# A change to a kernel

A Trainium2 kernel in raw Bass. Each change is traced through the code before it is run; then its result is given, and at the end why.

## The inputs

From the reference program:

~~~python
kernel_name = 'mk_seq_postln_d1_jaxref_r8_e93d8a'
~~~

The reference program's inputs, by name, type and shape:

~~~text
L0_attn_x: float32 [2, 2048, 128]
L0_attn_W_in: float32 [128, 512]
L0_attn_conv_w: float32 [256, 1, 4]
L0_attn_conv_b: float32 [256]
L0_attn_W_x: float32 [256, 33]
L0_attn_A_log: float32 [256, 16]
L0_attn_D_param: float32 [256]
L0_attn_dt_bias: float32 [256]
L0_attn_W_out: float32 [256, 128]
L0_ffn_w_gate: float32 [352, 128]
L0_ffn_w_up: float32 [352, 128]
L0_ffn_w_down: float32 [128, 352]
~~~

## The kernel

This version passes the check below.

~~~python
from contextlib import ExitStack
import concourse.bass as bass
from concourse import mybir
F32 = mybir.dt.float32
BF16 = mybir.dt.bfloat16
I32 = mybir.dt.int32
ALU = mybir.AluOpType
ACT = mybir.ActivationFunctionType
AX_X = mybir.AxisListType.X
P = 128
T = 512
TT = T // P
DM = 128
NH = 2
DI = NH * P
NS = 16
NTAP = 4
HALO = NTAP - 1
FI = 352
FJ = -(-FI // P)
FP = FJ * P
QB = 16
XBLK = TT * DM // QB
HBLK = TT * FI // QB
WCOLS = 2 * FP + FI
EPS = 1e-5
EXPONENT = 0x7F800000
HALF_BIT = 0x00400000
MAGIC = float(2 ** 22)
SHRINK = 1.0 + 2.0 ** -22
N_DECAY, N_DRIVE, N_H, N_CROW, N_PROD = 4, 4, 4, 4, 4
VEC_STATES = (13, 15)
PAIRED = (2, 8)
LOOK = 2
LAG = 2
WARM_UP = 18
WARM_UP_MORE = 5
HID_STEPS = (1, 2, 3, 4, 5, 6, 7, 10)
HID_PLACES = ((3, 0), (3, 1), (3, 2), (4, 0), (4, 1), (4, 2), (5, 0), (8, 0))
X1_PLACES = ((10, 2), (10, 2), (10, 2), (10, 2), (11, 0), (11, 1), (11, 2), (12, 2))
WEIGHT_PLACES = ((5, 0), (5, 1), (5, 2), (6, 0), (6, 2), (7, 0), (7, 2), (8, 0), (8, 2), (9, 2))
NORM1_PLACES = ((6, 1), (6, 2), (7, 0))
NORM2_PLACES = ((12, 2), (12, 2), (12, 2))
KEEP_LAG = 3
class Chunk:
    def __init__(self, block, side):
        self.block, self.side = block, side
        self.i = block * 2 + side
    def next(self):
        return Chunk(self.block, 1) if self.side == 0 else Chunk(self.block + 1, 0)
    def prev(self):
        return Chunk(self.block - 1, 1) if self.side == 0 else Chunk(self.block, 0)
def is_chunk(c, i):
    return isinstance(c.i, int) and c.i == i
def due(count):
    return not isinstance(count, int) or count > 0
def mamba_ffn_program(nc, x, W_in, conv_w, conv_b, W_x, A_log, D_param, dt_bias, W_out,
                      w_gate, w_up, w_down, eye, selector, out):
    n_seq, seq_len, _ = x.shape
    n_chunks = n_seq * seq_len // T
    assert n_seq == 2 and seq_len % T == 0 and n_chunks % 2 == 0
    ctx = ExitStack()
    with ctx:
        def sb(name, shape, dt=F32):
            return ctx.enter_context(nc.sbuf_tensor(name, shape, dt))
        def bank(name):
            return ctx.enter_context(nc.psum_tensor(name, [P, T], F32))
        def sem(name):
            return ctx.enter_context(nc.semaphore(name))
        ident = sb("ident", [P, P])
        sel = sb("sel", [3 * 2 * NS, 2 * NS, P], BF16)
        w_in = sb("w_in", [P, 2 * DI])
        taps_bc = sb("taps_bc", [P, DI, NTAP])
        w_conv = sb("w_conv", [P, NTAP, DI])
        conv_bias = sb("conv_bias", [P, NH])
        w_x = sb("w_x", [P, NH, 2 * NS + 1])
        w_dt = sb("w_dt", [P, NH, P])
        a_neg = sb("a_neg", [P, NH, NS])
        d_skip = sb("d_skip", [P, NH])
        dt_b = sb("dt_b", [P, NH])
        w_out = sb("w_out", [P, NH, DM])
        gate_t = sb("gate_t", [P, FP])
        up_t = sb("up_t", [P, FP])
        down_t = sb("down_t", [P, FJ, DM])
        zeros = sb("zeros", [P, T], BF16)
        minus_half = sb("minus_half", [P, TT])
        eps = sb("eps", [P, TT])
        minus_one = sb("minus_one", [P, TT])
        x_rows = sb("x_rows", [P, 2, TT, DM])
        x_t = sb("x_t", [P, 2, HALO + T])
        xc = sb("xc", [P, 2, NH, T])
        silu_z = sb("silu_z", [P, 2, NH, T])
        bc_rest = sb("bc_rest", [2 * NS, T])
        bc_mid = sb("bc_mid", [2 * NS, T], BF16)
        bc_parts = sb("bc_parts", [3 * 2 * NS, 2, T], BF16)
        dt_in = sb("dt_in", [P, NH, T])
        dt_e = sb("dt_e", [P, NH, T])
        dt = sb("dt", [P, 2, NH, T])
        u = sb("u", [P, 2, NH, T])
        decay = sb("decay", [P, N_DECAY, NH, T])
        drive = sb("drive", [P, N_DRIVE, NH, T])
        h = sb("h", [P, N_H, NH, T])
        c_row = sb("c_row", [P, N_CROW, T])
        prod = sb("prod", [P, N_PROD, NH, T])
        state = sb("state", [P, 2, NH, NS])
        y_gated = sb("y_gated", [P, NH, T])
        x_res = sb("x_res", [P, TT, DM])
        s1_rows = sb("s1_rows", [P, TT, DM])
        s2_rows = sb("s2_rows", [P, TT, DM])
        stats = sb("stats", [P, TT, 6])
        wait_carrier = sb("wait_carrier", [P, 1])
        mean_var = sb("mean_var", [P, 2, TT, 2])
        minus_mean = sb("minus_mean", [P, 2, TT])
        rstd = sb("rstd", [P, 2, TT])
        shift = sb("shift", [P, 2, TT])
        x1 = sb("x1", [P, 2, TT, DM])
        q_scale = sb("q_scale", [P, HBLK])
        q_inv = sb("q_inv", [P, HBLK])
        q_n = sb("q_n", [P, TT * FI])
        q_m = sb("q_m", [P, TT * FI])
        x1_q = sb("x1_q", [P, TT, DM])
        x1_qt = sb("x1_qt", [P, T])
        gate = sb("gate", [P, TT, FI])
        hid = sb("hid", [P, TT, FI])
        w_raw = gate[:, :, :].rearrange("p t f -> p (t f)")[:, 0:WCOLS]
        w_quant = hid[:, :, :].rearrange("p t f -> p (t f)")[:, 0:3 * FP]
        hid_q = sb("hid_q", [P, TT, FP])
        hid_qt = sb("hid_qt", [P, FJ, T])
        out_rows = sb("out_rows", [P, TT, DM])
        b_bank = [bank(f"b_bank{i}") for i in range(2)]
        c_bank = bank("c_bank")
        y_bank = [bank(f"y_bank{i}") for i in range(NH)]
        w_bank = [bank(f"w_bank{i}") for i in range(3)]
        loaded = sem("loaded")
        loaded_ffn = sem("loaded_ffn")
        zeros_ready = sem("zeros_ready")
        ws_pool = sem("ws_pool")
        ws_vec = sem("ws_vec")
        ws_act = sem("ws_act")
        ws_pe = sem("ws_pe")
        x_in = [sem(f"x_in{i}") for i in range(2)]
        x_turned = sem("x_turned")
        halo_moved = sem("halo_moved")
        xt_ready = sem("xt_ready")
        conv_done = sem("conv_done")
        xc_ready = sem("xc_ready")
        z_done = sem("z_done")
        z_ready = sem("z_ready")
        bc_done = sem("bc_done")
        bc_hi = sem("bc_hi")
        bc_r1 = sem("bc_r1")
        bc_mi = sem("bc_mi")
        bc_ready = sem("bc_ready")
        r_done = sem("r_done")
        v_ready = sem("v_ready")
        sp_abs = sem("sp_abs")
        sp_exp = sem("sp_exp")
        sp_ln = sem("sp_ln")
        dt_ready = sem("dt_ready")
        u_ready = sem("u_ready")
        b_rep = sem("b_rep")
        c_rep = sem("c_rep")
        c_ready = sem("c_ready")
        decay_ready = sem("decay_ready")
        drive_ready = sem("drive_ready")
        h_ready = sem("h_ready")
        state_kept = sem("state_kept")
        pool_prod = sem("pool_prod")
        vec_prod = sem("vec_prod")
        paired = sem("paired")
        summed = sem("summed")
        skip_ready = sem("skip_ready")
        y_out = sem("y_out")
        y_ready = sem("y_ready")
        xr_in = sem("xr_in")
        o_done = sem("o_done")
        res1 = sem("res1")
        bn1 = sem("bn1")
        mv1 = sem("mv1")
        var1 = sem("var1")
        mean1 = sem("mean1")
        rstd1 = sem("rstd1")
        shift1 = sem("shift1")
        x1_ready = sem("x1_ready")
        qx = sem("qx")
        qx_turned = sem("qx_turned")
        qxt_ready = sem("qxt_ready")
        gate_done = sem("gate_done")
        up_done = sem("up_done")
        gate_ready = sem("gate_ready")
        hid_ready = sem("hid_ready")
        qh = sem("qh")
        qh_turned = sem("qh_turned")
        qht_ready = sem("qht_ready")
        down_done = sem("down_done")
        res2 = sem("res2")
        bn2 = sem("bn2")
        mv2 = sem("mv2")
        var2 = sem("var2")
        mean2 = sem("mean2")
        rstd2 = sem("rstd2")
        shift2 = sem("shift2")
        rows_ready = sem("rows_ready")
        stored = sem("stored")
        def steps(c, s):
            return c.i * NS + (s + 1)
        def by_vector(c, s):
            return is_chunk(c, n_chunks - 1) and s in VEC_STATES
        def pool_prods(c, s):
            return c.i * NS + sum(not by_vector(c, t) for t in range(s + 1))
        def vec_prods(c, s):
            return sum(by_vector(c, t) for t in range(s + 1))
        def pairs(c, s):
            return c.i * len(PAIRED) + sum(t <= s for t in PAIRED)
        def back(c, s, n):
            s -= n
            while s < 0:
                c, s = c.prev(), s + NS
            if isinstance(c.i, int) and c.i < 0:
                return None
            return c, s
        def ahead(c, s, n):
            s += n
            while s >= NS:
                c, s = c.next(), s - NS
            return c, s
        up_bank = (w_bank[1], w_bank[2], w_bank[0], w_bank[1])
        gate_bank = (w_bank[0], w_bank[1], w_bank[2], w_bank[0])
        turn_qh_bank = (w_bank[2],) * FJ
        conv_bank = z_bank = (w_bank[0], w_bank[1])
        bc_bank, r_bank, turn_x_bank, turn_qx_bank = w_bank[0], w_bank[1], w_bank[2], w_bank[2]
        out_bank, down_bank = w_bank[2], w_bank[0]
        last_turn_qh_bank = (b_bank[0], b_bank[1], c_bank)
        last_down_bank = y_bank[1]
        def run(eng, body, tail):
            half = n_chunks // 2
            body(Chunk(-1, 1), True, False, False, False)
            body(Chunk(0, 0), True, True, False, False)
            body(Chunk(0, 1), True, True, True, False)
            body(Chunk(1, 0), True, True, True, True)
            with eng.Fori(1, half - 1, 1) as j:
                body(Chunk(j, 1), True, True, True, True)
                body(Chunk(j + 1, 0), True, True, True, True)
            body(Chunk(half - 1, 1), False, True, True, True)
            tail(Chunk(half - 1, 1), Chunk(half - 1, 0))
        n_loads, n_loads_ffn = 8, 7
        block = ctx.enter_context(nc.Block())
        @block.sync
        def _(sp):
            def load(dst, src, slow=False, to=loaded):
                sp.dma_start(dst, src, allow_slow_non_contiguous=slow).then_inc(to, 16)
            def load_rows(k):
                if due(k.i - 1):
                    sp.wait_ge(x_turned, k.i - 1)
                sp.dma_start(x_rows[:, k.side], rows_of(x, k)).then_inc(x_in[k.side], 16)
            def store(k):
                sp.wait_ge(rows_ready, k.i + 1)
                sp.dma_start(rows_of(out, k), out_rows[:, :, :]).then_inc(stored, 16)
            def rows_of(t, k):
                return t[k.side, bass.ds(k.block * T, T), :].rearrange("(t p) d -> p t d", p=P)
            load_rows(Chunk(0, 0))
            load(ident[:, :], eye)
            load(taps_bc[:, :, :], conv_w.rearrange("d o k -> o d k").broadcast_to([P, DI, NTAP]))
            load(w_in[:, :], W_in)
            load(conv_bias[:, :], conv_b.rearrange("(h p) -> p h", p=P), slow=True)
            load(w_x[:, :, :], W_x.rearrange("(h p) n -> p h n", p=P))
            load(dt_b[:, :], dt_bias.rearrange("(h p) -> p h", p=P), slow=True)
            load(a_neg[:, :, :], A_log.rearrange("(h p) n -> p h n", p=P))
            load(sel[:, :, :], selector)
            load_rows(Chunk(0, 1))
            load(d_skip[:, :], D_param.rearrange("(h p) -> p h", p=P), slow=True, to=loaded_ffn)
            load(w_out[:, :, :], W_out.rearrange("(h p) n -> p h n", p=P), to=loaded_ffn)
            load(w_raw[:, 2 * FP:WCOLS], w_down, to=loaded_ffn)
            sp.wait_ge(ws_pool, 5)
            full = FI // P * P
            for n, w in enumerate((w_gate, w_up)):
                load(w_raw[:, n * FP:n * FP + full].rearrange("p (j d) -> p j d", d=DM),
                     w[0:full, :].rearrange("(j p) d -> p j d", p=P), to=loaded_ffn)
                load(w_raw[0:FI - full, n * FP + full:(n + 1) * FP], w[full:FI, :], to=loaded_ffn)
            def body(c, A, B, C, D):
                n, m, q = c.next(), c.prev(), c.prev().prev()
                if A and due(n.i - 1):
                    load_rows(n)
                if C:
                    if due(m.i):
                        sp.wait_ge(res1, m.i)
                    sp.dma_start(x_res[:, :, :], rows_of(x, m)).then_inc(xr_in, 16)
                if D and not is_chunk(q, 0):
                    store(q.prev())
            def tail(m, q):
                sp.wait_ge(res1, m.i)
                sp.dma_start(x_res[:, :, :], rows_of(x, m)).then_inc(xr_in, 16)
                store(q.prev())
                store(q)
                store(m)
            run(sp, body, tail)
            sp.wait_ge(stored, 16 * (n_chunks + 1))
        @block.tensor
        def _(pe):
            mm, turn = nc.tensor.matmul, nc.tensor.transpose
            def warm_up(n_products):
                for _ in range(n_products):
                    mm(w_bank[0][:, :], zeros[:, 0:P], zeros[:, :], start=True, stop=True)
            pe.wait_ge(zeros_ready, 1)
            warm_up(WARM_UP)
            pe.wait_ge(loaded, 16 * n_loads)
            def turn_weights():
                pe.wait_ge(ws_vec, SETUP_Q)
                pe.wait_ge(xt_ready, 2)
                pe.wait_ge(v_ready, 2)
                pe.wait_ge(bc_r1, 2)
                for n in range(3):
                    for j in range(FJ):
                        last = turn(w_bank[n][:, j * P:(j + 1) * P],
                                    w_quant[:, (n * FJ + j) * P:(n * FJ + j + 1) * P], ident[:, :])
                    last.then_inc(ws_pe, 1)
            def turn_x(k):
                if due(k.i):
                    pe.wait_ge(xt_ready, k.i)
                if due(k.i - 2):
                    pe.wait_ge(hid_ready, (k.i - 3) * TT + 2)
                pe.wait_ge(x_in[k.side], (k.block + 1) * 16)
                for t in range(TT):
                    last = turn(turn_x_bank[:, t * P:(t + 1) * P], x_rows[:, k.side, t], ident[:, :])
                last.then_inc(x_turned, 1)
            def conv(k, half, first):
                if first == 0 and due(k.i):
                    if half == 0:
                        pe.wait_ge(bc_r1, k.i)
                    else:
                        pe.wait_ge(v_ready, k.i)
                if first == 0 and due(k.i - 2):
                    pe.wait_ge(hid_ready, (k.i - 3) * TT + 3 + half)
                pe.wait_ge(xt_ready, k.i + 1)
                if is_chunk(k, 0) and half == 0 and first == 0:
                    pe.wait_ge(ws_vec, SETUP_0)
                for tap in range(first, first + 2):
                    last = mm(conv_bank[half][:, :], w_conv[:, tap, half * P:(half + 1) * P],
                              x_t[:, k.side, tap:tap + T], start=tap == 0, stop=tap == NTAP - 1)
                if first + 2 == NTAP:
                    last.then_inc(conv_done, 1)
            def z(k, half):
                pe.wait_ge(xc_ready, k.i * NH + half + 1)
                mm(z_bank[half][:, :], w_in[:, DI + half * P:DI + (half + 1) * P], x_t[:, k.side, HALO:HALO + T],
                   start=True, stop=True).then_inc(z_done, 1)
            def bc(k):
                pe.wait_ge(xc_ready, (k.i + 1) * NH)
                pe.wait_ge(z_ready, k.i * NH + 1)
                for half in range(NH):
                    last = mm(bc_bank[0:2 * NS, :], w_x[:, half, 0:2 * NS], xc[:, k.side, half],
                              start=half == 0, stop=half == NH - 1)
                last.then_inc(bc_done, 1)
            def r(k):
                pe.wait_ge(xc_ready, (k.i + 1) * NH)
                pe.wait_ge(z_ready, (k.i + 1) * NH)
                if is_chunk(k, 0):
                    pe.wait_ge(ws_pool, 1)
                for half in range(NH):
                    last = mm(r_bank[:, :], w_dt[:, half], xc[:, k.side, half], start=half == 0, stop=half == NH - 1)
                last.then_inc(r_done, 1)
            def rows(c, s):
                if s == 0:
                    pe.wait_ge(bc_ready, c.i + 1)
                if p := back(c, s, 2):
                    pe.wait_ge(drive_ready, steps(*p))
                mm(b_bank[s % 2][:, :], sel[:, s], bc_parts[:, c.side], start=True, stop=True).then_inc(b_rep, 1)
                if p := back(c, s, 1):
                    pe.wait_ge(c_ready, steps(*p))
                mm(c_bank[:, :], sel[:, NS + s], bc_parts[:, c.side], start=True, stop=True).then_inc(c_rep, 1)
            def add(c, s):
                if s + 1 in PAIRED:
                    return
                if s == 0 and due(c.i):
                    pe.wait_ge(y_out, c.i)
                if s in PAIRED:
                    pe.wait_ge(paired, pairs(c, s))
                elif by_vector(c, s):
                    pe.wait_ge(vec_prod, vec_prods(c, s))
                else:
                    pe.wait_ge(pool_prod, pool_prods(c, s))
                for half in range(NH):
                    last = mm(y_bank[half][:, :], ident[:, :], prod[:, ring_of["prod"](c, s), half],
                              start=s == 0, stop=s == NS - 1)
                last.then_inc(summed, 2 if s in PAIRED else 1)
            def add_skip(c):
                pe.wait_ge(skip_ready, c.i + 1)
                for half in range(NH):
                    mm(y_bank[half][:, :], ident[:, :], y_gated[:, half], start=False, stop=False)
            def out_proj(m, A):
                if A:
                    pe.wait_ge(xt_ready, m.i + 3)
                elif due(m.i):
                    pe.wait_ge(hid_ready, (m.i - 1) * TT + 2)
                pe.wait_ge(y_ready, m.i + 1)
                for t in range(TT):
                    for half in range(NH):
                        last = mm(out_bank[:, t * P:(t + 1) * P], y_gated[:, half, t * P:(t + 1) * P],
                                  w_out[:, half], start=half == 0, stop=half == NH - 1)
                last.then_inc(o_done, 1)
            def turn_qx(m, B):
                if B and due(m.i):
                    pe.wait_ge(qht_ready, m.i * FJ)
                pe.wait_ge(qx, (m.i + 1) * QSTEPS)
                for t in range(TT):
                    last = turn(turn_qx_bank[:, t * P:(t + 1) * P], x1_q[:, t], ident[:, :])
                last.then_inc(qx_turned, 1)
            def gate_proj(m, t):
                mm(gate_bank[t][:, 0:FI], x1_qt[:, t * P:(t + 1) * P], gate_t[:, 0:FI],
                   start=True, stop=True).then_inc(gate_done, 1)
            def up_proj(m, t):
                mm(up_bank[t][:, 0:FI], x1_qt[:, t * P:(t + 1) * P], up_t[:, 0:FI],
                   start=True, stop=True).then_inc(up_done, 1)
            def gate_0_1_2(m, A, B):
                if not B:
                    pe.wait_ge(hid_ready, m.i * TT)
                elif due(m.i):
                    pe.wait_ge(res2, m.i)
                else:
                    pe.wait_ge(bc_r1, m.i + 3)
                if A:
                    pe.wait_ge(v_ready, m.i + 3)
                elif B:
                    pe.wait_ge(hid_ready, m.i * TT)
                pe.wait_ge(qxt_ready, m.i + 1)
                gate_proj(m, 0)
                gate_proj(m, 1)
                gate_proj(m, 2)
            def gate_3_up_0_1(q):
                pe.wait_ge(gate_ready, q.i * TT + 1)
                gate_proj(q, 3)
                pe.wait_ge(gate_ready, q.i * TT + 2)
                up_proj(q, 0)
                pe.wait_ge(gate_ready, q.i * TT + 3)
                up_proj(q, 1)
            def up_2_3(q):
                pe.wait_ge(gate_ready, q.i * TT + 4)
                up_proj(q, 2)
                pe.wait_ge(hid_ready, q.i * TT + 1)
                up_proj(q, 3)
            def turn_qh(q, j, B):
                if B:
                    if j == 0:
                        pe.wait_ge(res1, q.i + 2)
                    else:
                        pe.wait_ge(qht_ready, q.i * FJ + j)
                elif j == 0:
                    pe.wait_ge(drive_ready, n_chunks * NS)
                    pe.wait_ge(c_ready, n_chunks * NS)
                    pe.wait_ge(qht_ready, q.i * FJ)
                pe.wait_ge(qh, (q.i + 1) * QSTEPS)
                bank = (turn_qh_bank if B else last_turn_qh_bank)[j]
                for t in range(TT):
                    last = turn(bank[:, t * P:(t + 1) * P], hid_q[:, t, j * P:(j + 1) * P], ident[:, :])
                last.then_inc(qh_turned, 1)
            def down(q, A, B):
                if A:
                    pe.wait_ge(bc_r1, q.i + 4)
                if not B:
                    pe.wait_ge(y_out, n_chunks)
                    pe.wait_ge(res2, q.i)
                pe.wait_ge(qht_ready, (q.i + 1) * FJ)
                bank = down_bank if B else last_down_bank
                for t in range(TT):
                    for j in range(FJ):
                        last = mm(bank[:, t * P:(t + 1) * P], hid_qt[:, j, t * P:(t + 1) * P], down_t[:, j],
                                  start=j == 0, stop=j == FJ - 1)
                last.then_inc(down_done, 1)
            def body(c, A, B, C, D):
                n, m, q = c.next(), c.prev(), c.prev().prev()
                for s in range(NS):
                    if B:
                        if s == 0 and is_chunk(c, 0):
                            for first in range(LOOK):
                                rows(c, first)
                        if s + LOOK < NS or A:
                            rows(*ahead(c, s, LOOK))
                    if D and s == 0: gate_3_up_0_1(q)
                    if D and s == 1: up_2_3(q)
                    if s == 0 and is_chunk(c, 1): turn_weights()
                    if s == 1 and is_chunk(c, 1):
                        pe.wait_ge(ws_act, 2 + 3)
                    if A and s == 2: turn_x(n)
                    if A and not B and s == 2: warm_up(WARM_UP_MORE)
                    if A and s == 3: conv(n, 0, 0)
                    if A and s == 4: conv(n, 0, 2)
                    if C and s == 5: out_proj(m, A)
                    if A and s == 6: conv(n, 1, 0)
                    if A and s == 7: conv(n, 1, 2)
                    if A and s == 8:
                        z(n, 0)
                        z(n, 1)
                    if A and s == 9: bc(n)
                    if A and s == 10: r(n)
                    if D and s == 8: turn_qh(q, 0, B)
                    if D and s == 9: turn_qh(q, 1, B)
                    if D and s == 10: turn_qh(q, 2, B)
                    if D and s == 11: down(q, A, B)
                    if C and s == 13: turn_qx(m, B)
                    if C and s == 15: gate_0_1_2(m, A, B)
                    if B and s == 14: add_skip(c)
                    p = back(c, s, LAG)
                    if p and B:
                        add(*p)
            def tail(m, q):
                for s in range(NS - LAG, NS):
                    add(m, s)
                gate_3_up_0_1(q)
                up_2_3(q)
                out_proj(m, False)
                turn_qx(m, False)
                gate_0_1_2(m, False, False)
                gate_3_up_0_1(m)
                up_2_3(m)
                for k in (q, m):
                    for j in range(FJ):
                        turn_qh(k, j, False)
                    down(k, False, False)
            run(pe, body, tail)
        @block.scalar
        def _(act):
            fn = nc.scalar.activation
            act.wait_ge(loaded, 16 * n_loads)
            fn(a_neg[:, :, :], a_neg[:, :, :], ACT.Exp).then_inc(ws_act, 1)
            act.wait_ge(ws_act, 1)
            nc.scalar.mul(a_neg[:, :, :], a_neg[:, :, :], -1.0).then_inc(ws_act, 1)
            act.wait_ge(ws_act, 2)
            act.wait_ge(ws_vec, 3)
            def keep_weights():
                act.wait_ge(ws_pe, 3)
                nc.scalar.copy(gate_t[:, :], w_bank[0][:, 0:FP]).then_inc(ws_act, 1)
                nc.scalar.copy(up_t[:, :], w_bank[1][:, 0:FP]).then_inc(ws_act, 1)
                nc.scalar.copy(down_t[:, :, :],
                               w_bank[2][:, 0:FP].rearrange("p (j d) -> p j d", d=DM)).then_inc(ws_act, 1)
            def keep_x(k):
                if due((k.i - 1) * NH):
                    act.wait_ge(conv_done, (k.i - 1) * NH)
                if due((k.i - 1) * NH):
                    act.wait_ge(z_done, (k.i - 1) * NH)
                if due(k.i - 1):
                    act.wait_ge(xt_ready, k.i - 1)
                nc.scalar.copy(x_t[:, k.side, 0:HALO], x_t[:, k.side, T:T + HALO]).then_inc(halo_moved, 1)
                act.wait_ge(halo_moved, k.i + 1)
                act.wait_ge(x_turned, k.i + 1)
                nc.scalar.copy(x_t[:, k.side, HALO:HALO + T], turn_x_bank[:, :]).then_inc(xt_ready, 1)
            def silu_x(k, half):
                act.wait_ge(conv_done, k.i * NH + half + 1)
                if due(k.i - 1):
                    act.wait_ge(skip_ready, k.i - 1)
                    act.wait_ge(u_ready, k.i - 1)
                fn(xc[:, k.side, half], conv_bank[half][:, :], ACT.Silu,
                   bias=conv_bias[:, half:half + 1]).then_inc(xc_ready, 1)
            def silu_of_z(k, half):
                act.wait_ge(z_done, k.i * NH + half + 1)
                if due(k.i - 1):
                    act.wait_ge(y_ready, k.i - 1)
                fn(silu_z[:, k.side, half], z_bank[half][:, :], ACT.Silu).then_inc(z_ready, 1)
            def first_part(k):
                act.wait_ge(bc_done, k.i + 1)
                if not (isinstance(k.i, int) and k.i < 2):
                    if due((k.i - 1) * NS):
                        act.wait_ge(c_rep, (k.i - 1) * NS)
                    if due((k.i - 1) * NS):
                        act.wait_ge(b_rep, (k.i - 1) * NS)
                nc.scalar.copy(bc_parts[0:2 * NS, k.side], bc_bank[0:2 * NS, :]).then_inc(bc_hi, 1)
            def dt_raw(k):
                act.wait_ge(r_done, k.i + 1)
                if due(k.i):
                    act.wait_ge(dt_ready, k.i)
                for half in range(NH):
                    last = fn(dt_in[:, half], r_bank[:, :], ACT.Identity, bias=dt_b[:, half:half + 1])
                last.then_inc(v_ready, 1)
            def second_part(k):
                act.wait_ge(bc_r1, k.i + 1)
                if due(k.i):
                    act.wait_ge(bc_ready, k.i)
                nc.scalar.copy(bc_mid[:, :], bc_rest[:, :]).then_inc(bc_mi, 1)
                nc.scalar.copy(bc_parts[2 * NS:4 * NS, k.side], bc_rest[:, :]).then_inc(bc_mi, 1)
            def softplus(k):
                act.wait_ge(v_ready, k.i + 1)
                fn(dt_e[:, :, :], dt_in[:, :, :], ACT.Abs).then_inc(sp_abs, 1)
                act.wait_ge(sp_abs, k.i + 1)
                fn(dt_e[:, :, :], dt_e[:, :, :], ACT.Exp, scale=-1.0).then_inc(sp_exp, 1)
                act.wait_ge(sp_exp, k.i + 1)
                fn(dt_e[:, :, :], dt_e[:, :, :], ACT.Ln, bias=1.0).then_inc(sp_ln, 1)
            def step(c, s):
                if s == 0:
                    act.wait_ge(dt_ready, c.i + 1)
                if p := back(c, s, N_DECAY):
                    act.wait_ge(h_ready, steps(*p))
                for half in range(NH):
                    last = fn(decay[:, ring_of["decay"](c, s), half], dt[:, c.side, half], ACT.Exp,
                              scale=a_neg[:, half, s:s + 1])
                last.then_inc(decay_ready, 1)
                act.wait_ge(c_rep, steps(c, s))
                if p := back(c, s, N_CROW):
                    if by_vector(*p):
                        act.wait_ge(vec_prod, vec_prods(*p))
                    else:
                        act.wait_ge(pool_prod, pool_prods(*p))
                nc.scalar.copy(c_row[:, ring_of["c_row"](c, s)], c_bank[:, :]).then_inc(c_ready, 1)
            def keep_state(c, s):
                act.wait_ge(h_ready, steps(c, s))
                nc.scalar.copy(state[:, c.side, :, s], h[:, ring_of["h"](c, s), :, T - 1]).then_inc(state_kept, 1)
            def skip(c):
                if due(c.i):
                    act.wait_ge(o_done, c.i)
                for half in range(NH):
                    last = fn(y_gated[:, half], xc[:, c.side, half], ACT.Identity, scale=d_skip[:, half:half + 1])
                last.then_inc(skip_ready, 1)
            def y_from_psum(m):
                act.wait_ge(summed, (m.i + 1) * NS)
                for half in range(NH):
                    last = nc.scalar.copy(y_gated[:, half], y_bank[half][:, :])
                last.then_inc(y_out, 1)
            def silu_gate(m, t):
                act.wait_ge(gate_done, m.i * TT + t + 1)
                if due(m.i * TT):
                    act.wait_ge(hid_ready, m.i * TT)
                fn(gate[:, t], gate_bank[t][:, 0:FI], ACT.Silu).then_inc(gate_ready, 1)
            def keep_qx(m):
                act.wait_ge(qx_turned, m.i + 1)
                if due(m.i * TT):
                    act.wait_ge(up_done, m.i * TT)
                nc.scalar.copy(x1_qt[:, :], turn_qx_bank[:, :]).then_inc(qxt_ready, 1)
            def norm(k, which, rows, dst, shift_sem, free, free_count, done):
                act.wait_ge(shift_sem, k.i + 1)
                if due(free_count):
                    act.wait_ge(free, free_count)
                for t in range(TT):
                    last = fn(dst[:, t], rows[:, t], ACT.Identity, scale=rstd[:, which, t:t + 1],
                              bias=shift[:, which, t:t + 1])
                last.then_inc(done, 1)
            def norm1(k):
                norm(k, 0, s1_rows, x1[:, k.side], shift1, res2, k.i - 1, x1_ready)
            def norm2(k):
                norm(k, 1, s2_rows, out_rows, shift2, stored, (k.i + 1) * 16, rows_ready)
            def keep_qh(q, j, B):
                act.wait_ge(qh_turned, q.i * FJ + j + 1)
                if due(q.i):
                    act.wait_ge(down_done, q.i)
                nc.scalar.copy(hid_qt[:, j], (turn_qh_bank if B else last_turn_qh_bank)[j][:, :]).then_inc(qht_ready, 1)
            def exp_tables():
                nc.scalar.preload_act_table_set("natural_log_exp_and_others")
            exp_tables()
            def body(c, A, B, C, D):
                n, m, q = c.next(), c.prev(), c.prev().prev()
                for s in range(NS):
                    if B:
                        step(c, s)
                        if p := back(c, s, KEEP_LAG):
                            keep_state(*p)
                    if D and s == 1:
                        for t in range(TT):
                            silu_gate(q, t)
                        exp_tables()
                    if D and not is_chunk(q, 0) and s == 2: norm2(q.prev())
                    if C and s == 4: y_from_psum(m)
                    if B and s == 13: skip(c)
                    if s == 2 and is_chunk(c, 1): keep_weights()
                    if A and s == 4: keep_x(n)
                    if A and s == 9:
                        silu_x(n, 0)
                        silu_x(n, 1)
                        silu_of_z(n, 0)
                        silu_of_z(n, 1)
                        exp_tables()
                    if C and s == 10: norm1(m)
                    if D and s == 10: keep_qh(q, 0, B)
                    if A and s == 11:
                        first_part(n)
                    if D and s == 12: keep_qh(q, 2, B)
                    if A and s == 12:
                        dt_raw(n)
                        if not B:
                            second_part(n)
                        softplus(n)
                    if D and s == 11: keep_qh(q, 1, B)
                    if A and B and s == 13: second_part(n)
                    if C and s == 15: keep_qx(m)
            def tail(m, q):
                for t in range(TT):
                    silu_gate(q, t)
                norm2(q.prev())
                y_from_psum(m)
                norm1(m)
                keep_qx(m)
                for t in range(TT):
                    silu_gate(m, t)
                for k in (q, m):
                    for j in range(FJ):
                        keep_qh(k, j, False)
                    norm2(k)
            run(act, body, tail)
        @block.vector
        def _(vec):
            V = nc.vector
            def quantise(step, q, base, src, blocks, dst, spread_n, buffers=(q_n, q_m, q_scale, q_inv)):
                width = blocks * QB
                n_, m_ = buffers[0][:, 0:width], buffers[1][:, 0:width]
                scale, inv = buffers[2][:, 0:blocks], buffers[3][:, 0:blocks]
                by_block = lambda t: t.rearrange("p (b k) -> p b k", k=QB)
                if step > 1:
                    vec.wait_ge(q, base + step - 1)
                if step == 1:
                    V.tensor_reduce(scale, by_block(src), AX_X, ALU.max, apply_absolute_value=True).then_inc(q, 1)
                if step == 2:
                    V.tensor_scalar(scale, scale, 1.0 / 6.0, 1e-12, ALU.mult, ALU.max).then_inc(q, 1)
                if step == 3:
                    V.tensor_scalar(inv, scale, SHRINK, None, ALU.mult).then_inc(q, 1)
                if step == 4:
                    V.reciprocal(inv, inv).then_inc(q, 1)
                if step == 5:
                    V.tensor_tensor(by_block(n_), by_block(src), inv.unsqueeze(2).broadcast_to([P, blocks, QB]),
                                    ALU.mult).then_inc(q, 1)
                if step == 6:
                    V.tensor_scalar(m_.bitcast(I32), n_.bitcast(I32), EXPONENT, HALF_BIT,
                                    ALU.bitwise_and, ALU.bitwise_or).then_inc(q, 1)
                if step == 7:
                    V.tensor_scalar(m_, m_, 1.5, MAGIC, ALU.max, ALU.mult).then_inc(q, 1)
                if step == 8:
                    V.tensor_tensor(n_, n_, m_, ALU.add).then_inc(q, 1)
                if step == 9:
                    V.tensor_tensor(n_, n_, m_, ALU.subtract).then_inc(q, 1)
                if step == 10:
                    V.tensor_tensor(dst, spread_n(n_), shape_scale(scale, blocks, spread_n), ALU.mult).then_inc(q, 1)
            def shape_scale(t, blocks, shape):
                return t[:, 0:blocks].unsqueeze(2).broadcast_to([P, blocks, QB]) if shape is by_blocks else \
                    t[:, 0:blocks].rearrange("p (t b) -> p t b", t=TT).unsqueeze(3).broadcast_to(
                        [P, TT, blocks // TT, QB])
            def by_blocks(t):
                return t.rearrange("p (b k) -> p b k", k=QB)
            def by_tiles(t):
                return t.rearrange("p (t b k) -> p t b k", t=TT, k=QB)
            V.memset(state[:, :, :, :], 0.0).then_inc(ws_vec, 1)
            V.memset(x_t[:, :, T:T + HALO], 0.0).then_inc(ws_vec, 1)
            V.memset(hid_q[:, :, :], 0.0).then_inc(ws_vec, 1)
            vec.wait_ge(loaded, 16 * n_loads)
            for tap in range(NTAP):
                last = V.tensor_tensor(w_conv[:, tap], w_in[:, 0:DI], taps_bc[:, :, tap], ALU.mult)
            last.then_inc(ws_vec, 1)
            assert SETUP_0 == 4
            def quantise_weights(step):
                if step == 1:
                    vec.wait_ge(loaded_ffn, 16 * n_loads_ffn)
                if step == 10:
                    vec.wait_ge(ws_pool, 6)
                quantise(step, ws_vec, SETUP_0, w_raw[:, :], WCOLS // QB, by_blocks(w_quant[:, 0:WCOLS]), by_blocks)
            def quantise_x1(step, m, D, last=False):
                if step == 1:
                    if last:
                        vec.wait_ge(summed, n_chunks * NS)
                    elif D:
                        vec.wait_ge(qh, m.i * QSTEPS)
                    else:
                        vec.wait_ge(ws_vec, SETUP_Q)
                    vec.wait_ge(x1_ready, m.i + 1)
                if step == 10 and due(m.i):
                    vec.wait_ge(qx_turned, m.i)
                quantise(step, qx, m.i * QSTEPS, x1[:, m.side].rearrange("p t d -> p (t d)"), XBLK,
                         by_blocks(x1_q[:, :, :].rearrange("p t d -> p (t d)")), by_blocks,
                         tuple(prod[:, b % N_PROD, b // N_PROD] for b in range(4)) if last else
                         (q_n, q_m, q_scale, q_inv))
            def quantise_hid(step, q, last=False):
                if step == 1 and last:
                    vec.wait_ge(qh, q.i * QSTEPS)
                if step == 1:
                    vec.wait_ge(qx, (q.i + 1) * QSTEPS)
                    vec.wait_ge(hid_ready, (q.i + 1) * TT)
                if step == 10 and due(q.i):
                    vec.wait_ge(qh_turned, q.i * FJ)
                quantise(step, qh, q.i * QSTEPS, hid[:, :, :].rearrange("p t f -> p (t f)"), HBLK,
                         hid_q[:, :, 0:FI].rearrange("p t (b k) -> p t b k", k=QB), by_tiles)
            def drive_step(c, s):
                if s == 0:
                    vec.wait_ge(u_ready, c.i + 1)
                vec.wait_ge(b_rep, steps(c, s))
                if p := back(c, s, N_DRIVE):
                    vec.wait_ge(h_ready, steps(*p))
                row = b_bank[s % 2][:, :].unsqueeze(1).broadcast_to([P, NH, T])
                V.tensor_tensor(drive[:, ring_of["drive"](c, s)], u[:, c.side], row, ALU.mult).then_inc(drive_ready, 1)
            def scan_step(c, s, half):
                if half == 0:
                    vec.wait_ge(decay_ready, steps(c, s))
                    vec.wait_ge(drive_ready, steps(c, s))
                if half == 0 and (p := back(c, s, N_H)):
                    if by_vector(*p):
                        vec.wait_ge(vec_prod, vec_prods(*p))
                    else:
                        vec.wait_ge(pool_prod, pool_prods(*p))
                    vec.wait_ge(state_kept, steps(*p))
                last = V.tensor_tensor_scan(h[:, ring_of["h"](c, s), half], decay[:, ring_of["decay"](c, s), half],
                                            drive[:, ring_of["drive"](c, s), half],
                                            state[:, c.side, half, s:s + 1], ALU.mult, ALU.add)
                if half == NH - 1:
                    last.then_inc(h_ready, 1)
            def weigh(c, s):
                vec.wait_ge(c_ready, steps(c, s))
                vec.wait_ge(h_ready, steps(c, s))
                if p := back(c, s, N_PROD):
                    vec.wait_ge(summed, steps(*p))
                row = c_row[:, ring_of["c_row"](c, s)].unsqueeze(1).broadcast_to([P, NH, T])
                V.tensor_tensor(prod[:, ring_of["prod"](c, s)], h[:, ring_of["h"](c, s)], row,
                                ALU.mult).then_inc(vec_prod, 1)
            def bc_rest1(k):
                vec.wait_ge(bc_done, k.i + 1)
                vec.wait_ge(bc_hi, k.i + 1)
                if due(k.i * 2):
                    vec.wait_ge(bc_mi, k.i * 2)
                V.tensor_tensor(bc_rest[:, :], bc_bank[0:2 * NS, :], bc_parts[0:2 * NS, k.side],
                                ALU.subtract).then_inc(bc_r1, 1)
            def third_part(k):
                vec.wait_ge(bc_mi, (k.i + 1) * 2)
                V.tensor_tensor(bc_parts[4 * NS:6 * NS, k.side], bc_rest[:, :], bc_mid[:, :],
                                ALU.subtract).then_inc(bc_ready, 1)
            def softplus(k):
                vec.wait_ge(sp_ln, k.i + 1)
                if due(k.i - 1):
                    vec.wait_ge(decay_ready, (k.i - 1) * NS)
                V.scalar_tensor_tensor(dt[:, k.side], dt_in[:, :, :], 0.0, dt_e[:, :, :], ALU.max,
                                       ALU.add).then_inc(dt_ready, 1)
            def dt_times_x(k):
                vec.wait_ge(dt_ready, k.i + 1)
                vec.wait_ge(xc_ready, (k.i + 1) * NH)
                V.tensor_tensor(u[:, k.side], dt[:, k.side], xc[:, k.side], ALU.mult).then_inc(u_ready, 1)
            def gate_y(m):
                vec.wait_ge(y_out, m.i + 1)
                vec.wait_ge(z_ready, (m.i + 1) * NH)
                V.tensor_tensor(y_gated[:, :, :], y_gated[:, :, :], silu_z[:, m.side], ALU.mult).then_inc(y_ready, 1)
            def add_rows(k, bank, done, other, rows, rows_read, res):
                vec.wait_ge(done, k.i + 1)
                if due(k.i):
                    vec.wait_ge(rows_read, k.i)
                V.tensor_tensor(rows[:, :, :], bank[:, :].rearrange("p (t d) -> p t d", d=DM),
                                other, ALU.add).then_inc(res, 1)
            def row_stats(k, rows, res, bn):
                vec.wait_ge(res, k.i + 1)
                for t in range(TT):
                    V.bn_stats(stats[:, t], rows[:, t]).then_inc(bn, 1)
            def mean_and_variance(k, which, bn, mv):
                vec.wait_ge(bn, (k.i + 1) * TT)
                V.memset(wait_carrier[:, :], 0.0)
                for t in range(TT):
                    V.bn_aggr(mean_var[:, which, t], stats[:, t]).then_inc(mv, 1)
            def norm1_stats(m, part):
                if part == 0:
                    vec.wait_ge(xr_in, (m.i + 1) * 16)
                    add_rows(m, out_bank, o_done, x_res[:, :, :], s1_rows, x1_ready, res1)
                if part == 1: row_stats(m, s1_rows, res1, bn1)
                if part == 2: mean_and_variance(m, 0, bn1, mv1)
            def norm2_stats(q, part, B):
                if part == 0:
                    add_rows(q, down_bank if B else last_down_bank, down_done, x1[:, q.side], s2_rows, rows_ready, res2)
                if part == 1: row_stats(q, s2_rows, res2, bn2)
                if part == 2: mean_and_variance(q, 1, bn2, mv2)
            def hidden(m, t):
                vec.wait_ge(up_done, m.i * TT + t + 1)
                vec.wait_ge(gate_ready, m.i * TT + t + 1)
                V.tensor_tensor(hid[:, t], gate[:, t], up_bank[t][:, 0:FI], ALU.mult).then_inc(hid_ready, 1)
            def between(c, A, C, D, s, place):
                n, m, q = c.next(), c.prev(), c.prev().prev()
                at = (s, place)
                if D:
                    if at == (1, 2):
                        hidden(q, 0)
                        hidden(q, 1)
                    if at == (2, 2):
                        hidden(q, 2)
                        hidden(q, 3)
                    for step, where in enumerate(HID_PLACES):
                        if at == where: quantise_hid(HID_STEPS[step], q)
                if is_chunk(c, 0):
                    for step, where in enumerate(WEIGHT_PLACES):
                        if at == where: quantise_weights(step + 1)
                if C:
                    for part, where in enumerate(NORM1_PLACES):
                        if at == where: norm1_stats(m, part)
                    for step, where in enumerate(X1_PLACES):
                        if at == where: quantise_x1(HID_STEPS[step], m, D)
                if A:
                    if at == (11, 1): bc_rest1(n)
                    if at == (12, 1): softplus(n)
                    if at == (13, 1): third_part(n)
                if D:
                    for part, where in enumerate(NORM2_PLACES):
                        if at == where: norm2_stats(q, part, True)
            def body(c, A, B, C, D):
                if not B:
                    bc_rest1(c.next())
                    third_part(c.next())
                    softplus(c.next())
                    dt_times_x(c.next())
                    return
                if is_chunk(c, 0):
                    drive_step(c, 0)
                for s in range(NS):
                    if s + 1 < NS or A:
                        drive_step(*ahead(c, s, 1))
                    between(c, A, C, D, s, 0)
                    scan_step(c, s, 0)
                    between(c, A, C, D, s, 1)
                    scan_step(c, s, 1)
                    if by_vector(c, s):
                        weigh(c, s)
                    between(c, A, C, D, s, 2)
            def tail(m, q):
                gate_y(m)
                for t in range(TT):
                    hidden(q, t)
                quantise_hid(1, q)
                for part in range(3):
                    norm1_stats(m, part)
                for step in range(2, 8):
                    quantise_hid(step, q)
                for step in range(1, QSTEPS + 1):
                    quantise_x1(step, m, True, last=True)
                quantise_hid(10, q)
                for t in range(TT):
                    hidden(m, t)
                for step in range(1, 6):
                    quantise_hid(step, m, last=True)
                for part in range(3):
                    norm2_stats(q, part, False)
                for step in range(6, QSTEPS + 1):
                    quantise_hid(step, m)
                for part in range(3):
                    norm2_stats(m, part, False)
            run(vec, body, tail)
        @block.gpsimd
        def _(pool):
            G = nc.gpsimd
            G.memset(zeros[:, :], 0.0).then_inc(zeros_ready, 1)
            pool.wait_ge(loaded, 16 * n_loads)
            for half in range(NH):
                last = G.tensor_copy(w_dt[:, half], w_x[:, half, 2 * NS:2 * NS + 1].broadcast_to([P, P]))
            last.then_inc(ws_pool, 1)
            G.memset(minus_half[:, :], -0.5).then_inc(ws_pool, 1)
            G.memset(minus_one[:, :], -1.0).then_inc(ws_pool, 1)
            G.memset(out_rows[:, :, :], 0.0).then_inc(stored, 16)
            G.memset(eps[:, :], EPS).then_inc(ws_pool, 1)
            G.memset(w_raw[:, 0:2 * FP], 0.0).then_inc(ws_pool, 1)
            G.memset(w_quant[:, WCOLS:], 0.0).then_inc(ws_pool, 1)
            def weigh(c, s):
                pool.wait_ge(c_ready, steps(c, s))
                pool.wait_ge(h_ready, steps(c, s))
                if p := back(c, s, N_PROD):
                    pool.wait_ge(summed, steps(*p))
                row = c_row[:, ring_of["c_row"](c, s)].unsqueeze(1).broadcast_to([P, NH, T])
                G.tensor_tensor(prod[:, ring_of["prod"](c, s)], h[:, ring_of["h"](c, s)], row,
                                ALU.mult).then_inc(pool_prod, 1)
            def pair(c, s):
                pool.wait_ge(pool_prod, pool_prods(c, s))
                total = prod[:, ring_of["prod"](c, s)]
                G.tensor_tensor(total, total, prod[:, ring_of["prod"](c, s - 1)], ALU.add).then_inc(paired, 1)
            def inverse_deviation(k, which, mv, var, mean, rstd_sem, shift_sem, normed):
                if due(k.i):
                    pool.wait_ge(normed, k.i)
                pool.wait_ge(mv, (k.i + 1) * TT)
                G.tensor_tensor(rstd[:, which], mean_var[:, which, :, 1], eps[:, :], ALU.add).then_inc(var, 1)
                G.tensor_tensor(minus_mean[:, which], mean_var[:, which, :, 0], minus_one[:, :],
                                ALU.mult).then_inc(mean, 1)
                pool.wait_ge(var, k.i + 1)
                G.tensor_tensor(rstd[:, which], rstd[:, which], minus_half[:, :], ALU.pow).then_inc(rstd_sem, 1)
                pool.wait_ge(rstd_sem, k.i + 1)
                pool.wait_ge(mean, k.i + 1)
                G.tensor_tensor(shift[:, which], minus_mean[:, which], rstd[:, which], ALU.mult).then_inc(shift_sem, 1)
            def round_up(q, base, blocks):
                n_, m_ = q_n[:, 0:blocks * QB], q_m[:, 0:blocks * QB]
                pool.wait_ge(q, base + 7)
                G.tensor_tensor(n_, n_, m_, ALU.add).then_inc(q, 1)
            def round_down(q, base, blocks):
                n_, m_ = q_n[:, 0:blocks * QB], q_m[:, 0:blocks * QB]
                pool.wait_ge(q, base + 8)
                G.tensor_tensor(n_, n_, m_, ALU.subtract).then_inc(q, 1)
            pool.wait_ge(ws_pool, 6)
            def dt_times_x(k):
                pool.wait_ge(dt_ready, k.i + 1)
                pool.wait_ge(xc_ready, (k.i + 1) * NH)
                if due(k.i - 1):
                    pool.wait_ge(drive_ready, (k.i - 1) * NS)
                G.tensor_tensor(u[:, k.side], dt[:, k.side], xc[:, k.side], ALU.mult).then_inc(u_ready, 1)
            def gate_y(m):
                pool.wait_ge(y_out, m.i + 1)
                pool.wait_ge(z_ready, (m.i + 1) * NH)
                G.tensor_tensor(y_gated[:, :, :], y_gated[:, :, :], silu_z[:, m.side], ALU.mult).then_inc(y_ready, 1)
            def body(c, A, B, C, D):
                n, m, q = c.next(), c.prev(), c.prev().prev()
                for s in range(NS):
                    if B and not by_vector(c, s):
                        weigh(c, s)
                    if B and s in PAIRED:
                        pair(c, s)
                    if C and s == 2: gate_y(m)
                    if B and D and s == 4: round_up(qh, q.i * QSTEPS, HBLK)
                    if B and D and s == 5: round_down(qh, q.i * QSTEPS, HBLK)
                    if C and s == 6: inverse_deviation(m, 0, mv1, var1, mean1, rstd1, shift1, x1_ready)
                    if B and C and s == 10:
                        round_up(qx, m.i * QSTEPS, XBLK)
                        round_down(qx, m.i * QSTEPS, XBLK)
                    if D and s == 12: inverse_deviation(q, 1, mv2, var2, mean2, rstd2, shift2, rows_ready)
                    if A and B and s == 12: dt_times_x(n)
            def tail(m, q):
                inverse_deviation(m, 0, mv1, var1, mean1, rstd1, shift1, x1_ready)
                round_up(qh, q.i * QSTEPS, HBLK)
                round_down(qh, q.i * QSTEPS, HBLK)
                inverse_deviation(q, 1, mv2, var2, mean2, rstd2, shift2, rows_ready)
                inverse_deviation(m, 1, mv2, var2, mean2, rstd2, shift2, rows_ready)
            run(pool, body, tail)
QSTEPS = 10
SETUP_0 = 4
SETUP_Q = SETUP_0 + QSTEPS
RINGS = {"decay": N_DECAY, "drive": N_DRIVE, "h": N_H, "c_row": N_CROW, "prod": N_PROD}
ring_of = {name: (lambda c, s, n=n: s % n) for name, n in RINGS.items()}
_INS = ["L0_attn_x", "L0_attn_W_in", "L0_attn_conv_w", "L0_attn_conv_b", "L0_attn_W_x", "L0_attn_A_log",
        "L0_attn_D_param", "L0_attn_dt_bias", "L0_attn_W_out", "L0_ffn_w_gate", "L0_ffn_w_up", "L0_ffn_w_down"]
def kernel(**inputs):
    import ml_dtypes
    import numpy as np
    from concourse import bacc
    from concourse.bass_utils import run_bass_kernel_spmd
    nc = bacc.Bacc("TRN2", target_bir_lowering=False, num_devices=1)
    arrays, args = {}, []
    def give(name, a):
        arrays[name] = np.ascontiguousarray(a)
        args.append(nc.dram_tensor(name, a.shape, mybir.dt.from_np(a.dtype), kind="ExternalInput").ap())
    for name in _INS:
        give(f"in_{name}", np.asarray(inputs[name]))
    rows = 2 * NS
    give("eye", np.eye(P, dtype=np.float32))
    pick = np.tile(np.eye(rows, dtype=np.float32), (3, 1))
    give("selector", np.repeat(pick[:, :, None], P, axis=2).astype(ml_dtypes.bfloat16))
    shape = inputs["L0_attn_x"].shape
    out = nc.dram_tensor("out", shape, F32, kind="ExternalOutput").ap()
    mamba_ffn_program(nc, *args, out)
    r = run_bass_kernel_spmd(nc, [arrays], core_ids=[0])
    return r.results[0]["out"]
~~~

## The check

Each version is built for the chip and then run in the instruction-level simulator with its race detector on. The run must end, and the outputs must be finite and agree with the reference within bounds. A version can fail by a data race, a semaphore race, a deadlock, NaN or inf, wrong values, a read of memory that it has not written, or a refusal by the build. The simulator fills memory that was never written with NaN and refuses most reads of bytes that still belong to an earlier tile. The race detector takes semaphore waits and drains, with what follows from them, as order. Queue order serves between TensorE's matmuls and transposes, except in the row-tile case below; on another engine it does not order a compute instruction's write after an earlier compute instruction's read, whatever the distance. It also counts as data races, when nothing orders them, two engines on one PSUM bank and 32-partition quadrant, reads included; two matmuls from different row tiles of one tiling mode into one bank and quadrant; and two Pool instructions in which different Q7 cores both read or both write the same 16 partitions, the cores being counted from each operand's start partition. A wait on an engine's compute instruction covers its earlier compute instructions. Most reads of SBUF or PSUM bytes last written under another tensor's name are refused, padding included.

## Change 1, to the kernel above

~~~diff
--- before.py
+++ after.py
@@ -654,7 +654,7 @@
                             silu_gate(q, t)
                         exp_tables()
                     if D and not is_chunk(q, 0) and s == 2: norm2(q.prev())
-                    if C and s == 4: y_from_psum(m)
+                    if C and s == 5: y_from_psum(m)
                     if B and s == 13: skip(c)
                     if s == 2 and is_chunk(c, 1): keep_weights()
                     if A and s == 4: keep_x(n)
~~~

### Trace

1. The diff has one hunk, in the ScalarE `body`. `if C and s == 4: y_from_psum(m)` becomes `s == 5`. It touches `y_bank[0]` and `y_bank[1]` (read), `y_gated` (written), the wait on `summed` and the increment of `y_out`. No shape, index or count changes. On the ScalarE queue the call now follows `keep_x(n)` of s = 4, then `step(c, 5)` and `keep_state(c, 2)`.

2. The users of `y_out` are these.
 - TensorE `add(c, s)`: `if s == 0 and due(c.i): pe.wait_ge(y_out, c.i)`.
 - GpSimd `gate_y(m)`: `pool.wait_ge(y_out, m.i + 1)`.
 - VectorE `gate_y` in the tail.
 - TensorE `down` when not B: `pe.wait_ge(y_out, n_chunks)`.

 The only increment is in `y_from_psum`. The first call is in `body(Chunk(0, 1), True, True, True, False)`, so c.i = 1 and m.i = 0.

3. Operands: `y_from_psum` still copies fp32 from two PSUM banks to SBUF on ScalarE, which may read PSUM. Its wait, `summed >= (m.i + 1) * NS` = 16, is unchanged. The adds of chunk 0 end with (0, 14) and (0, 15), which TensorE issues at s = 0 and s = 1 of chunk 1 through `back(c, s, LAG)` with LAG = 2. They precede everything below, so this wait can be met.

4. Question: what does TensorE need before it can pass `add(1, 0)`, and where does that add stand? By hand for c.i = 1:
 - s = 0: `rows(*ahead(c, 0, 2))` = rows(1, 2), then turn_weights, then add(0, 14).
 - s = 1: rows(1, 3), the `ws_act` wait for 5, then add(0, 15).
 - s = 2: rows(1, 4), turn_x(2), then add(1, 0). `s + 1 in PAIRED` is 1 in (2, 8), false, so the add is not skipped. It waits `y_out >= 1`.
 - s = 3: rows(1, 5) comes only after that add.

 At the wait, TensorE has issued `c_rep` increments up to step (1, 4), a total of 16 + 5 = 21.

5. The `ws_act >= 5` wait at TensorE s = 1 could be suspected of shifting too. `keep_weights` on ScalarE is at s = 2, after step(1, 2), which needs `c_rep >= 19`. rows(1, 2) supplies it at TensorE s = 0. The wait sits far ahead of the moved call and is unaffected.

6. ScalarE for c.i = 1: step(1, 3) needs `c_rep >= 20`, from rows(1, 3), and step(1, 4) needs `c_rep >= 21`, from rows(1, 4). Both are issued before add(1, 0). In the version before the change, `y_from_psum(0)` came right here and raised `y_out` to 1.

7. Now `keep_x(2)` comes next. It waits `conv_done >= 2`, `z_done >= 2`, `xt_ready >= 1`, its own `halo_moved`, and `x_turned >= 3`. turn_x(2) is issued at TensorE s = 2 ahead of the add, so `x_turned` reaches 3. Its own waits are `xt_ready >= 2` and the x_in load, with `due(0)` false for `hid_ready`. `keep_x(2)` therefore completes.

8. Then comes step(1, 5). The decay half waits for `h_ready` of (1, 1), which VectorE can reach. After it comes `act.wait_ge(c_rep, steps(c, s))`, with steps(1, 5) = 16 + 6 = 22. The 22nd `c_rep` increment is in rows(1, 5), on TensorE at s = 3, behind add(1, 0), which waits `y_out >= 1`. The `y_out` increment is in `y_from_psum(0)`, now behind step(1, 5) on ScalarE. The cycle is TensorE add(1, 0) → ScalarE y_from_psum(0) → ScalarE step(1, 5) → TensorE rows(1, 5) → TensorE add(1, 0).

9. Could a queue run past its wait? The Trainium skill states that ScalarE is strict FIFO and that TensorE matmuls start and complete in program order; only LDWEIGHTS is pulled ahead. So rows(1, 5) cannot overtake add(1, 0), and the copy of `y_bank` cannot overtake the wait in step(1, 5). No other instruction increments `c_rep` or `y_out`, so the cycle holds on every schedule.

10. Remaining places: is there a race before that point? The accesses reached earlier keep their order. The moved copy never runs, so its reads of `y_bank` and writes of `y_gated` conflict with nothing. GpSimd `gate_y(0)` at s = 2 also waits for `y_out >= 1` and stops there. Later trips and the tail, whose call is unchanged, are never reached.

11. Weighing: the one finding is a closed cycle at chunk 1, certain on every schedule, with no race, bad value or build refusal found ahead of it. The forecast is that the run stops in a deadlock, with TensorE waiting on `y_out >= 1` and ScalarE on `c_rep >= 22`.

Verdict before the run: it deadlocks (chance of passing: 2 in 100).

### Result

The version deadlocked.

~~~text
DeadlockException: Deadlock detected!
simulate(): machine quiescent with 5 timeline(s) still parked — deadlock:
  Core 0: PE waits for ACT, ACT waits for PE.
  The program has branches, so an instruction said to be still to come may never run.
  Core 0: PE is stuck at I-396 (EventSemaphore, just before kernel.py:382): y_out (Sem140) is 0 and must be >= 1. ACT I-1887 (TensorCopy, kernel.py:613) would add 1, but comes 4 instructions after I-1881, where ACT is stuck; 5 more instructions would add to it.
  Core 0: ACT is stuck at I-1881 (EventSemaphore, just before kernel.py:600): c_rep (Sem129) is 21 and must be >= 22. PE I-402 (Matmult, kernel.py:369) would add 1, but comes 4 instructions after I-396, where PE is stuck; 74 more instructions would add to it.
  Core 0: SP is stuck at I-76 (DMACopy, kernel.py:287): res1 (Sem144) is 0 and must be >= 1. DVE I-3298 (TensorTensor, kernel.py:833) would add 1, but comes 18 instructions after I-3271, where DVE is stuck; 5 more instructions would add to it.
  Core 0: DVE is stuck at I-3271 (EventSemaphore, just before kernel.py:780): b_rep (Sem128) is 21 and must be >= 22. PE I-400 (Matmult, kernel.py:366) would add 1, but comes 3 instructions after I-396, where PE is stuck; 74 more instructions would add to it.
  Core 0: PL is stuck at I-4767 (EventSemaphore, just before kernel.py:984): y_out (Sem140) is 0 and must be >= 1. ACT I-1887 (TensorCopy, kernel.py:613) would add 1, but comes 4 instructions after I-1881, where ACT is stuck; 5 more instructions would add to it.
~~~

## Trying a fix

Step 8 of the trace found this fault: PE is stuck on y_out (0, needs 1) and ACT on c_rep (21, needs 22). DVE's b_rep wait and PL's y_out wait stem from it. A repair can raise y_out before step(c, 5), still within s == 5.

~~~diff
--- before.py
+++ after.py
@@ -646,4 +646,5 @@
                 n, m, q = c.next(), c.prev(), c.prev().prev()
                 for s in range(NS):
+                    if C and s == 5: y_from_psum(m)
                     if B:
                         step(c, s)
@@ -655,5 +656,4 @@
                         exp_tables()
                     if D and not is_chunk(q, 0) and s == 2: norm2(q.prev())
-                    if C and s == 5: y_from_psum(m)
                     if B and s == 13: skip(c)
                     if s == 2 and is_chunk(c, 1): keep_weights()
~~~

The copy stays in iteration 5, after keep_x(n), but ahead of step(c, 5), so y_out rises without rows(c, 5). The new risk is keep_x(n) holding it back; that call needs turn_x(n), which TensorE issues before add(c, 0), and whose hid_ready wait needs only hidden(q, 1) at place (1, 2). Waits guarding y_bank and y_gated and all counts are unchanged, and x_turned already covers earlier TensorE work. A pass is expected. Chance of passing: 93 in 100.

The patched version passed the check.

The pass confirms that `y_out` can rise before `step(c, 5)` and that the wait for `keep_x(n)` closes no new cycle; it was not run on a chip. The patch cures the fault and adds no wait. It gives up part of the change: the call no longer follows `step(c, 5)`, so it only changes places with `keep_x(n)`, and where A is false the ScalarE order is that of the kernel before change 1.

## Why change 1 failed

The deciding rule is from the code: each queue takes its waits in order, and here each of the two increments stands behind the wait for the other. The kernel before change 1 was protected because its call at s = 4 stood before `step(1, 5)`.

A chip would be harmed: the Trainium skill's page "Debugging Trainium Hangs" names an unsatisfiable set of semaphore waits as a cause (not run on a chip).

The trace in hindsight. The forecast of the trace was right, and by the real cause. Step 8 decided it, with step 4's count. Step 7's claim that `keep_x(2)` completes is borne out, since ACT is stuck later, at the `c_rep` wait. Step 10's claim that `gate_y(0)` stops on `y_out` matches PL.

The result settles that no race or refusal was met first. The patched version passes with `keep_x(n)` still ahead of the call, which fits step 7.

To carry over. When a call that raises a semaphore moves later on an in-order queue, list the waits it now stands behind, and check that none needs an increment that another engine issues only after waiting, directly or through further engines, for that call. Here moving the call behind one more `step` was enough: TensorE runs `rows` LOOK = 2 steps ahead and `add` LAG = 2 steps behind, so `rows(1, 4)` is the last one before the wait in `add(1, 0)`.
